# A change to a kernel

A Trainium2 kernel in raw Bass. Each change is traced through the code before it is run; then its result is given, and at the end why.

## The inputs

From the reference program:

~~~python
kernel_name = 'mk_decoder_preln_d1_seqx_r4_a85ea0'
~~~

The reference program's inputs, by name, type and shape:

~~~text
x: float32 [16, 128, 256]
ctx_1024: float32 [16, 128, 256]
L0_attn_Wq: float32 [256, 1024]
L0_attn_Wk: float32 [256, 1024]
L0_attn_Wv: float32 [256, 1024]
L0_attn_Wr: float32 [1024, 256]
L0_xattn_w_q: float32 [256, 1024]
L0_xattn_w_k: float32 [256, 1024]
L0_xattn_w_v: float32 [256, 1024]
L0_xattn_w_o: float32 [1024, 256]
L0_ffn_w_in: float32 [1024, 256]
L0_ffn_w_out: float32 [256, 512]
L0_ffn_w1: float32 [1024, 256]
L0_ffn_w2: float32 [8, 256, 512]
L0_ffn_wg: float32 [2, 256]
L0_ffn_we: float32 [8, 256]
L0_ffn_gb: float32 [2]
L0_ffn_eb: float32 [8]
~~~

## The kernel

This version passes the check below. Parts that the changes do not touch are left out, as marked.

~~~python
from contextlib import ExitStack
import concourse.bass as bass
from concourse import mybir
F32 = mybir.dt.float32
F32R = mybir.dt.float32r
ACT = mybir.ActivationFunctionType
ALU = mybir.AluOpType
AX = mybir.AxisListType
P = 128
B, S, D = 16, 128, 256
HEADS, HD = 16, 64
INNER = HEADS * HD
# ... lines 13 to 15 left out
NG = GROUPS + NE
# ... lines 17 to 21 left out
TPG = 4
GT = TPG * P
NGRP = B // TPG
KT = D // P
PAIRS = HEADS // 2
# ... lines 27 to 36 left out
BUFS = 3
HSLOTS = 12
def build(nc, x, ctxT, wq, wk, wv, wr, xq, xk, xv, xr, w1, win, wout, w2, wgate, bgate, out):
    ctx = ExitStack()
    with ctx:
# ... lines 42 to 49 left out
        ident = sb("ident", [P, P])
# ... lines 51 to 60 left out
        psS, psW, psT, psA = ps("psS"), ps("psW"), ps("psT"), ps("psA")
# ... lines 62 to 72 left out
        zT_mm, z_hi, z_lo = sem("zT_mm"), sem("z_hi"), sem("z_lo")
        qk_mm, q_copied, k_copied = sem("qk_mm"), sem("q_copied"), sem("k_copied")
        v_mm, v_copied = sem("v_mm"), sem("v_copied")
        s_seen = sem("s_seen")
        s_mm, min_done, exp_done, recip_done, prob_done = (
            sem("s_mm"), sem("min_done"), sem("exp_done"), sem("recip_done"), sem("prob_done"))
        pT_mm, pT0_copied, pT1_copied = sem("pT_mm"), sem("pT0_copied"), sem("pT1_copied")
        oT_mm, oT_hi, oT_lo = sem("oT_mm"), sem("oT_hi"), sem("oT_lo")
        proj_mm, res_done = sem("proj_mm"), sem("res_done")
        gate_mm, gate_biased, gate_T, gate_copied, gate_step, gate_exp = (
# ... lines 83 to 100 left out
        def flat(ap):
            return ap.rearrange("p a b -> p (a b)")
# ... lines 103 to 106 left out
        def product(o, lhs, rhs, start, stop, **kw):
            (lh, ll), (rh, rl) = lhs, rhs
            nc.tensor.matmul(o, lh, rl, start=start, stop=False, **kw)
            nc.tensor.matmul(o, lh, rh, start=False, stop=False, **kw)
            return nc.tensor.matmul(o, ll, rh, start=False, stop=stop, **kw)
        def ln_stats(dve, g, row_g, loaded=()):
            for t in range(TPG):
                if loaded:
                    dve.wait_ge(loaded[t], 16)
                nc.vector.bn_stats(bnst[:, t, :], row_tile(row_g, t)).then_inc(bn_done, 1)
            dve.wait_ge(bn_done, (g + 1) * TPG)
            dve.sem_inc(bn_seen, 1)
            for t in range(TPG):
                nc.vector.bn_aggr(mv[:, t, :], bnst[:, t, :]).then_inc(mv_done, 1)
        def ln_rows(dve, g, row_g):
            dve.wait_ge(rstd_done, g + 1)
            if not (isinstance(g, int) and g == 0):
                dve.wait_ge(zT_mm, g * KT)
            for t in range(TPG):
                nc.vector.tensor_scalar(z[:, t, :], row_tile(row_g, t), mv[:, t, 0:1], rstd[:, t:t + 1],
                                        ALU.subtract, ALU.mult).then_inc(z_done, 1)
# ... lines 128 to 132 left out
        def ln_rows_pool(pool, g, row_g, tiles):
            if 0 in tiles:
                pool.wait_ge(rstd_done, g + 1)
                pool.wait_ge(zT_mm, g * KT)
                pool.sem_inc(rstd_seen, 1)
            for t in tiles:
                nc.gpsimd.tensor_tensor(z[:, t, :], row_tile(row_g, t), mv[:, t, 0:1].broadcast_to([P, D]),
                                        ALU.subtract).then_inc(z_centred, 1)
            pool.wait_ge(z_centred, g * TPG + tiles[-1] + 1 - TPG)
# ... lines 142 to 163 stand in the diff
            for i in range(2):
                half = flat(xres[:, bass.ds((G - sub * NGRP) * TPG + 2 * i, 2), :])
                r = nc.vector.tensor_tensor(half, psA[:, i, :], half, ALU.add)
            r.then_inc(res_done, 1)
        L0 = 2 * NGRP
        ORDER = (1, 2, 0, 3)
        def gate_logits(pe, n, z_g, bank):
            pe.wait_ge(z_lo, (n + L0 + 1) * KT)
            for k in range(KT):
                mm = product(psW[0:NG, bank, :], (gws[0][:, k, :], gws[1][:, k, :]), (z_g[0][:, k, :], z_g[1][:, k, :]),
                             k == 0, k == KT - 1)
            mm.then_inc(gate_mm, 1)
        def gate_bias(act, n, dst, bank):
            act.wait_ge(gate_mm, n + 1)
            nc.scalar.activation(dst[0:NG, :], psW[0:NG, bank, :], ACT.Identity, bias=gbias[:, 0:1]).then_inc(gate_biased, 1)
        def gate_transposes(pe, n, src):
            pe.wait_ge(gate_biased, n + 1)
            for t in range(TPG):
                c = (ORDER[n] * TPG + t) * NG
                tr = nc.tensor.transpose(psW[:, 1, c:c + NG], src[0:NG, t * P:(t + 1) * P], ident[0:NG, 0:NG])
            tr.then_inc(gate_T, 1)
# ... lines 185 to 188 left out
        w1s = [sb(f"w1_{n}", [P, KT, 2 * HID], F32R) for n in ("hi", "lo")]
        graw = sb("graw", [P, KT, NG])
        gbias = sb("gbias", [NG, 1])
        gws = [sb(f"gw_{n}", [P, KT, NG], F32R) for n in ("hi", "lo")]
# ... lines 193 to 200 left out
        def wait_lo(eng, name):
            before = PIECES[:PIECES.index(name) + 1]
            by_pool = sum(n in BY_POOL for n in before)
            if name in BY_POOL:
                eng.wait_ge(w_lo_pool, by_pool)
            else:
                eng.wait_ge(w_lo, len(before) - by_pool)
# ... lines 208 to 216 left out
        def weights_lo(dve, n, dst, hi, scale=1.0):
            dve.wait_ge(w_hi, n + 1)
            nc.vector.scalar_tensor_tensor(dst, piece(n, dst.shape), scale, hi.bitcast(F32),
                                           ALU.mult, ALU.subtract).then_inc(w_lo, 1)
        def weights_lo_pool(pool, n, dst, hi):
            pool.wait_ge(w_hi, n + 1)
            nc.gpsimd.tensor_tensor(dst, piece(n, dst.shape), hi.bitcast(F32), ALU.subtract).then_inc(w_lo_pool, 1)
# ... lines 224 to 226 left out
        z_of = {1: z1, 2: z2, 0: (zhi, zlo)}
# ... lines 228 to 232 left out
        before = sb("before", [P, P], F32R)
# ... lines 234 to 244 left out
        with att:
            def ab(name, shape, dt=F32):
                return sb(name, shape, dt, att)
# ... lines 248 to 252 left out
            chi = ab("chi", [P, KT, GT], F32R)
            clo = ab("clo", [P, KT, GT], F32R)
            q = ab("q", [P, GT])
# ... lines 256 to 266 stand in the diff
            def columns(w, src, c, scale):
                return (k_rows(src)[:, :, c], wh[w][:, :, c], wl[w][:, :, c], scale)
# ... lines 269 to 278 left out
            pieces += [(k_rows(w1)[:, :, c], w1s[0][:, :, c], w1s[1][:, :, c], 1.0) for c in (lower, upper)]
            pieces += [(k_rows(win), wq_hi[:], wq_lo[:], 1.0)]
            late_sources = [k_rows(wout)]
# ... lines 282 to 292 stand in the diff
            def swaps(G, j):
                return [(PIECES.index(n), n in BY_POOL) for n in SWAPS.get((G, j), ())] if isinstance(G, int) else []
            block = att.enter_context(nc.Block())
            @block.sync
            def _(sp):
# ... lines 298 to 312 left out
                sp.dma_start(hs.rearrange("(t p) d -> p t d", p=P),
                             above[:].unsqueeze(1).broadcast_to([P, NT, HID])).then_inc(slots_zero, 16)
# ... lines 315 to 327 left out
            def _(pool):
                nc.gpsimd.memset(ident[:], 0.0).then_inc(zeroed, 1)
# ... lines 330 to 339 left out
                def step(G, j, after):
                    s = G * PAIRS + j
# ... lines 342 to 349 stand in the diff
                        nc.gpsimd.tensor_tensor(flat(clo[:]), flat(craw), flat(chi[:]).bitcast(F32),
                                                ALU.subtract).then_inc(c_lo, 1)
                    if j == LN_AT:
# ... lines 353 to 359 stand in the diff
                        ln_rows_pool(pool, G + 1, G + 1 - after * NGRP, range(t, t + 2))
                    for n, by_pool in swaps(G, j):
                        _, hi, lo, _ = pieces[n]
                        if by_pool:
                            weights_lo_pool(pool, n, lo, hi)
# ... lines 365 to 398 left out
            def _(act):
# ... lines 400 to 403 left out
                def split_context(cg):
                    act.wait_ge(ctx_in, (cg + 1) * 16)
                    nc.scalar.activation(flat(chi[:]), flat(craw), ACT.Copy).then_inc(c_hi, 1)
                def q_copy(G, j):
                    act.wait_ge(qk_mm, 2 * (G * PAIRS + j) + 1)
                    nc.scalar.activation(q[:], psW[:, Q, :], ACT.Copy).then_inc(q_copied, 1)
                def v_copy(G, half, t, bank):
# ... lines 411 to 453 stand in the diff
                        _, hi, _, scale = pieces[n]
                        weights_hi(act, n, hi, scale)
                    if isinstance(G, int) and (G, j) == GATE_AT:
                        act.wait_ge(gate_in, 32)
                        nc.scalar.activation(gws[0][:], graw[:], ACT.Copy).then_inc(g_hi, 1)
# ... lines 459 to 472 stand in the diff
                    for j in range(PEEL, PAIRS):
                        step(G, j, 0)
# ... lines 475 to 480 left out
                with act.Fori(NGRP, 2 * NGRP - 1) as G:
                    for j in range(PEEL, PAIRS):
                        step(G, j, 1)
                    for j in range(PEEL):
                        step(G + 1, j, 1)
# ... lines 486 to 515 stand in the diff
                            dve.sem_inc(s_seen, 1)
                            for n in range(TPG):
                                sc = psS[:, i, n * P:(n + 1) * P]
                                m = nc.vector.tensor_tensor_reduce(sc, sc, mask[:], 1.0, LARGE, ALU.add, ALU.min,
                                                                   nmin[:, i * TPG + n:i * TPG + n + 1])
                        else:
# ... lines 522 to 534 stand in the diff
                        ln_stats(dve, G + 1, row_g)
# ... lines 536 to 557 stand in the diff
                            weights_lo(dve, n, lo, hi, scale)
                    if isinstance(G, int) and (G, j) == GATE_AT:
                        dve.wait_ge(g_hi, 1)
                        nc.vector.tensor_tensor(gws[1][:], graw[:], gws[0][:].bitcast(F32),
                                                ALU.subtract).then_inc(g_lo, 1)
                def first_lo(n):
                    weights_lo(dve, n, pieces[n][2], pieces[n][1], pieces[n][3])
                dve.sem_inc(res_done, 1)
# ... lines 566 to 575 stand in the diff
                for g in range(1, NGRP):
                    dve.wait_ge(x_in[g - 1], 16)
# ... lines 578 to 586 left out
                with dve.Fori(NGRP, 2 * NGRP - 1) as G:
                    for j in range(PEEL, PAIRS):
                        step(G, j, 1, causal=False)
                    for j in range(PEEL):
# ... lines 591 to 606 stand in the diff
                        g = G + j // PAIRS
# ... lines 608 to 628 stand in the diff
                    c = slice(half * HC, (half + 1) * HC)
                    r = slice(t * P, (t + 1) * P)
                    for k in range(KT):
# ... lines 632 to 645 stand in the diff
                    if not first:
                        pe.wait_ge(exp_done, 2 * s)
                    for b in range(TPG):
                        c = slice(b * P, (b + 1) * P)
                        for h, r in enumerate(head_rows):
                            mm = nc.tensor.matmul(psS[:, h, c], q[r, c], kt[r, c], start=True, stop=True,
# ... lines 652 to 734 stand in the diff
                    for j in range(PEEL, PAIRS):
                        step(0, G, j, 0)
# ... lines 737 to 742 left out
                with pe.Fori(NGRP, 2 * NGRP - 1) as G:
                    for j in range(PEEL, PAIRS):
                        step(1, G, j, 1)
                    for j in range(PEEL):
# ... lines 747 to 769 stand in the diff
            def fb(name, shape, dt=F32):
                return sb(name, shape, dt, ffn)
            wouts = hi_lo("wout", [P, HT, D], ffn)
# ... lines 773 to 775 left out
            zs = [z_of[0], z_of[1], z_of[2], z3]
# ... lines 777 to 819 left out
            Y_BANKS = [psT[:, 0, 0:D], psT[:, 1, 0:D], psW[:, 1, 0:D]]
# ... lines 821 to 833 left out
            ROUND = (range(0, 3 * TPG), range(3 * TPG, B))
# ... lines 835 to 885 left out
            def _(act):
# ... lines 887 to 894 left out
                def split(name):
# ... lines 896 to 899 left out
                    nc.scalar.activation(hids[0][:, m, :], silu[:, u % 2, :], ACT.Copy).then_inc(h_hi, 1)
                def w2_hi_part(i):
                    k, c = W2_PARTS[i]
                    act.wait_ge(w2_in[k], 16)
                    nc.scalar.activation(w2s[0][:, k, c], w2s[1][:, k, c].bitcast(F32), ACT.Copy).then_inc(w2_hi, 1)
                def exps(r):
                    tiles = slice(ROUND[r][0], ROUND[r][-1] + 1)
                    act.wait_ge(gate_step, r * GSTEPS + 4)
                    nc.scalar.activation(flat(probs[:, tiles, :]), flat(logits[:, tiles, :]), ACT.Exp).then_inc(gate_exp, 1)
                    act.preload_act_table(ACT.Silu)
# ... lines 910 to 916 stand in the diff
                unit(3)
                unit(4)
                act.preload_act_table(ACT.Exp)
# ... lines 920 to 936 left out
                def expert_hi(i):
# ... lines 938 to 940 left out
                    nc.scalar.activation(flat(hT(0, i)), T_BANKS[i % BUFS], ACT.Copy).then_inc(hT_hi, 1)
                def copy_rows(i):
# ... lines 943 to 945 left out
                    nc.scalar.activation(y_rows(i), Y_BANKS[i % BUFS], ACT.Copy).then_inc(y_copied, 1)
# ... lines 947 to 958 left out
            def _(dve):
# ... lines 960 to 969 left out
                def of_round(r):
                    tiles = slice(ROUND[r][0], ROUND[r][-1] + 1)
                    by_group = [t[:, tiles, GROUPS:NG].rearrange("p t (g e) -> p t g e", g=GROUPS) for t in (logits, probs)]
                    return tiles, logits[:, tiles, 0:GROUPS], by_group[0], probs[:, tiles, 0:GROUPS], by_group[1]
                def gate_maxima(r):
                    tiles, lg, le, _, _ = of_round(r)
# ... lines 976 to 981 left out
                def gate_ranks(r, between=None):
                    tiles, _, _, pg, pe4 = of_round(r)
# ... lines 984 to 1031 left out
                def logits_copy(r):
                    dve.wait_ge(gate_T, (NGRP - 1, NGRP)[r])
                    first, behind = ROUND[r][0], ROUND[r][-1] + 1
                    nc.vector.tensor_copy(flat(logits[:, first:behind, :]),
                                          psW[:, 1, first * NG:behind * NG]).then_inc(gate_copied, 1)
                def unit(u):
                    name = UNITS[u]
                    dve.wait_ge(silu_done, u + 1)
                    if name[0] == "H":
                        T = int(name[1:])
# ... lines 1042 to 1049 left out
                def split(name):
# ... lines 1051 to 1105 left out
                def add_shared(g):
# ... lines 1107 to 1110 left out
                    for i in range(2):
                        half = flat(xres[:, g * TPG + 2 * i:g * TPG + 2 * i + 2, :])
                        nc.vector.tensor_tensor(half, psA[:, i, :], half, ALU.add).then_inc(shared_added, 1)
                def add_routed(i):
                    T = OUT_ORDER[i]
# ... lines 1116 to 1125 left out
                dve.wait_ge(res_done, L0 + 1)
                ln_stats(dve, 3 + L0, 3)
                unit(0)
                logits_copy(0)
# ... lines 1130 to 1136 stand in the diff
                gate_ranks(0, between=3)
                logits_copy(1)
# ... lines 1139 to 1164 left out
                for i in range(NT):
                    dve.wait_ge(hT_hi, i + 1)
                    nc.vector.tensor_tensor(flat(hT(1, i)), T_BANKS[i % BUFS], flat(hT(0, i)).bitcast(F32),
                                            ALU.subtract).then_inc(hT_lo, 1)
# ... lines 1169 to 1186 left out
            def _(pe):
                def unit(name):
# ... lines 1189 to 1195 stand in the diff
                        pe.wait_ge(y_copied, NT)
                    if name[0] == "H":
                        T = int(name[1:])
                        for half in range(2):
                            for k in range(KT):
                                mm = token_half(pair, zs[T // TPG], T % TPG, half, k)
                    else:
# ... lines 1203 to 1205 left out
                        for half in range(2):
                            c = slice(half * HID + m * P, half * HID + (m + 1) * P)
                            for k in range(KT):
                                mm = product(pair[:, half, :], (wins[0][:, k, c], wins[1][:, k, c]),
                                             (zs[g][0][:, k, :], zs[g][1][:, k, :]), k == 0, k == KT - 1)
                    mm.then_inc(ab_mm, 1)
                def shared_out(g):
# ... lines 1213 to 1216 left out
                    else:
                        pe.wait_ge(res_done, L0 + 1)
                    for k in range(HT):
                        pe.wait_ge(h_lo, n * HT + k + 1)
                        for t in range(TPG):
                            r = slice(t * P, (t + 1) * P)
                            mm = product(psA[:, t // 2, (t % 2) * D:(t % 2 + 1) * D], (hids[0][:, k, r], hids[1][:, k, r]),
                                         (wouts[0][:, k, :], wouts[1][:, k, :]), k == 0 and t % 2 == 0, k == HT - 1,
                                         skip_group_check=True)
                    mm.then_inc(shared_mm, 1)
                def slot_counts():
# ... lines 1228 to 1230 left out
                    for t in range(B):
                        mm = nc.tensor.matmul(slots_ps[:, t + 1:B + 1, :], ones[:],
                                              sel[:, t, :].unsqueeze(1).broadcast_to([P, B - t, NE]), start=False,
                                              stop=t == B - 1, skip_group_check=True)
                    mm.then_inc(slot_mm, 1)
# ... lines 1236 to 1242 stand in the diff
                gate_transposes(pe, 3, logitsT)
                unit("H9")
# ... lines 1245 to 1262 left out
                def offset_of(i):
                    return pe.value_load(offsets[0:1, i:i + 1], min_val=0, max_val=(NE - 1) * D)
                def expert(i, offset):
                    pe.wait_ge(hT_lo, i + 1)
                    if i >= BUFS:
                        pe.wait_ge(y_copied, i - BUFS + 1)
                    for k in range(HT):
                        mm = product(Y_BANKS[i % BUFS], (hT(0, i)[:, k, :], hT(1, i)[:, k, :]),
                                     tuple(w[:, k, bass.ds(offset, D)] for w in w2s), k == 0, k == HT - 1)
                    mm.then_inc(y_mm, 1)
                pe.wait_ge(h_done, BEHIND)
                pe.wait_ge(experts_known, 1)
                pe.wait_ge(w2_lo, len(W2_PARTS))
# ... lines 1276 to 1285 stand in the diff
                        shared_out(0)
                    if name == "S20":
# ... lines 1288 to 1316 left out
~~~

## The check

Each version is built for the chip and then run in the instruction-level simulator with its race detector on. The run must end, and the outputs must be finite and agree with the reference within bounds. A version can fail by a data race, a semaphore race, a deadlock, NaN or inf, wrong values, a read of memory that it has not written, or a refusal by the build. The simulator fills memory that was never written with NaN and refuses most reads of bytes that still belong to an earlier tile. The race detector takes semaphore waits and drains, with what follows from them, as order. Queue order serves between TensorE's matmuls and transposes, except in the row-tile case below; on another engine it does not order a compute instruction's write after an earlier compute instruction's read, whatever the distance. It also counts as data races, when nothing orders them, two engines on one PSUM bank and 32-partition quadrant, reads included; two matmuls from different row tiles of one tiling mode into one bank and quadrant; and two Pool instructions in which different Q7 cores both read or both write the same 16 partitions, the cores being counted from each operand's start partition. A wait on an engine's compute instruction covers its earlier compute instructions. Most reads of SBUF or PSUM bytes last written under another tensor's name are refused, padding included.

## Change 1, to the kernel above

~~~diff
--- before.py
+++ after.py
@@ -142,22 +142,26 @@
             for t in tiles:
                 nc.gpsimd.tensor_tensor(z[:, t, :], z[:, t, :], rstd[:, t:t + 1].broadcast_to([P, D]),
                                         ALU.mult).then_inc(z_done, 1)
-        def z_transposes(pe, g, banks):
+        Z_MIXED = ((1, psT[:, 0, :]), (0, psW[:, 0, :]))
+        Z_FIRST = ((1, psW[:, 0, :]), (0, psT[:, 0, :]))
+        Z_IN_T = ((1, psT[:, 0, :]), (0, psT[:, 1, :]))
+        Z_IN_W = ((1, psW[:, 0, :]), (0, psW[:, 1, :]))
+        def z_transposes(pe, g, halves):
             pe.wait_ge(z_done, (g + 1) * TPG)
-            for k in range(KT):
+            for k, bank in halves:
                 for t in range(TPG):
-                    mm = nc.tensor.transpose(banks[:, k, t * P:(t + 1) * P], z[:, t, k * P:(k + 1) * P], ident[:])
+                    mm = nc.tensor.transpose(bank[:, t * P:(t + 1) * P], z[:, t, k * P:(k + 1) * P], ident[:])
                 mm.then_inc(zT_mm, 1)
-        def z_split_hi(act, g, banks, hi=None):
+        def z_split_hi(act, g, halves, hi=None):
             hi = zhi if hi is None else hi
-            for k in range(KT):
-                act.wait_ge(zT_mm, g * KT + k + 1)
-                nc.scalar.activation(hi[:, k, :], banks[:, k, :], ACT.Copy).then_inc(z_hi, 1)
-        def z_split_lo(dve, g, banks, split=None):
+            for n, (k, bank) in enumerate(halves):
+                act.wait_ge(zT_mm, g * KT + n + 1)
+                nc.scalar.activation(hi[:, k, :], bank, ACT.Copy).then_inc(z_hi, 1)
+        def z_split_lo(dve, g, halves, split=None):
             hi, lo = split or (zhi, zlo)
-            for k in range(KT):
-                dve.wait_ge(z_hi, g * KT + k + 1)
-                nc.vector.tensor_tensor(lo[:, k, :], banks[:, k, :], hi[:, k, :].bitcast(F32),
+            for n, (k, bank) in enumerate(halves):
+                dve.wait_ge(z_hi, g * KT + n + 1)
+                nc.vector.tensor_tensor(lo[:, k, :], bank, hi[:, k, :].bitcast(F32),
                                         ALU.subtract).then_inc(z_lo, 1)
         def residual(dve, G, sub):
             dve.wait_ge(proj_mm, (G + 1) * PAIRS)
@@ -256,11 +260,11 @@
             kt = ab("kt", [P, GT])
             v = ab("v", [P, TPG, INNER])
             nmin = ab("nmin", [P, TPG * 2])
-            prob = ab("prob", [P, TPG * 2, P])
+            prob = [ab(f"prob{n}", [P, TPG * 2, P]) for n in range(2)]
             psums = ab("psums", [P, TPG * 2])
-            rsum = ab("rsum", [P, TPG * 2])
+            rsum = [ab(f"rsum{n}", [P, TPG * 2]) for n in range(2)]
             pT = ab("pT", [P, 2, GT])
-            oT = [ab(f"oT_{n}", [P, 2, TPG, P], F32R) for n in ("hi", "lo")]
+            oT = [ab(f"oT_{n}", [P, TPG, P], F32R) for n in ("hi", "lo")]
             Q, K, V = 0, 1, 2
             HC, HP = INNER // 2, PAIRS // 2
             lower, upper = slice(0, HC), slice(HC, INNER)
@@ -282,11 +286,13 @@
             SWAPS = {(0, 0): ("wq upper", "wr lower"), (0, 1): ("wk upper",), (0, 2): ("wr upper",),
                      (NGRP - 1, 3): ("xq lower",), (NGRP - 1, 4): ("xk lower",), (NGRP - 1, 5): ("xv lower",),
                      (NGRP - 1, 7): ("xv upper",), (NGRP, 0): ("xr lower", "xq upper"), (NGRP, 1): ("xk upper",),
-                     (NGRP, 2): ("xr upper",), (2 * NGRP - 1, 3): ("w1 lower",), (2 * NGRP - 1, 5): ("w1 upper",)}
+                     (NGRP, 3): ("xr upper",), (2 * NGRP - 1, 3): ("w1 lower",), (2 * NGRP - 1, 5): ("w1 upper",)}
             assert len(pieces) == PIECES.index("wout")
             STEPS = 2 * NGRP * PAIRS
             PEEL = 3
             LN_AT = PEEL
+            V_AT = 2
+            ZT_AT = PAIRS - 2
             GATE_AT = (2 * NGRP - 1, 4)
             N_CONST = 4
             head_rows = [slice(h * HD, (h + 1) * HD) for h in range(2)]
@@ -342,8 +348,8 @@
                     for i in range(2):
                         pool.wait_ge(recip_done, 2 * s + i + 1)
                         r = slice(i * TPG, (i + 1) * TPG)
-                        nc.gpsimd.tensor_tensor(prob[:, r, :], prob[:, r, :],
-                                                rsum[:, r].unsqueeze(2).broadcast_to([P, TPG, P]),
+                        nc.gpsimd.tensor_tensor(prob[j % 2][:, r, :], prob[j % 2][:, r, :],
+                                                rsum[j % 2][:, r].unsqueeze(2).broadcast_to([P, TPG, P]),
                                                 ALU.mult).then_inc(prob_done, 1)
                     if j == PAIRS - 2 and after == 1:
                         pool.wait_ge(c_hi, G + 2 - NGRP)
@@ -353,7 +359,7 @@
                         ln_scale(pool, G + 1)
                     if after == 2 and j == LN_AT + 1:
                         ln_scale(pool, L0 + 1)
-                    if after == 2 and j == PAIRS - 2:
+                    if after == 2 and j == PAIRS - 1:
                         ln_scale(pool, L0 + 2)
                     if after < 2 and j in (LN_AT + 1, LN_AT + 2):
                         t = (j - LN_AT - 1) * 2
@@ -411,43 +417,45 @@
                     act.wait_ge(v_mm, G * 2 * TPG + half * TPG + t + 1)
                     nc.scalar.activation(v[:, t, half * HC:(half + 1) * HC], psW[:, bank, :], ACT.Copy).then_inc(v_copied, 1)
                 def pT_copy(s):
-                    act.wait_ge(pT_mm, 2 * s - 1)
+                    act.wait_ge(pT_mm, 2 * s + 1)
                     nc.scalar.activation(pT[:, 0, :], psT[:, 0, :], ACT.Copy).then_inc(pT0_copied, 1)
-                def oT_split(s, parity):
-                    act.wait_ge(oT_mm, s)
-                    nc.scalar.activation(flat(oT[0][:, parity, :, :]), psT[:, 1, :], ACT.Copy).then_inc(oT_hi, 1)
-                def step(G, j, after, depth=2):
+                def oT_split(s):
+                    act.wait_ge(oT_mm, s + 1)
+                    nc.scalar.activation(flat(oT[0][:]), psW[:, 1, :], ACT.Copy).then_inc(oT_hi, 1)
+                def step(G, j, after, depth=3):
                     s = G * PAIRS + j
+                    if depth > 2:
+                        oT_split(s - 3)
                     if depth > 1:
-                        oT_split(s - 1, j % 2)
-                    if depth > 0:
-                        pT_copy(s)
+                        pT_copy(s - 2)
                     for i in range(2):
                         act.wait_ge(min_done, 2 * s + i + 1)
-                        if depth > 0:
-                            act.wait_ge(pT_mm, 2 * s + i - 1)
+                        if i == 0 and depth > 1:
+                            act.wait_ge(pT_mm, 2 * (s - 1))
                         for n in range(i * TPG, (i + 1) * TPG):
-                            e = nc.scalar.activation(prob[:, n, :], flat(psS[:])[:, n * P:(n + 1) * P], ACT.Exp,
+                            e = nc.scalar.activation(prob[j % 2][:, n, :], flat(psS[:])[:, n * P:(n + 1) * P], ACT.Exp,
                                                      bias=nmin[:, n:n + 1], scale=-1.0, accum_out=psums[:, n:n + 1])
                         e.then_inc(exp_done, 1)
                         if i == 0 and (j + 1 < PAIRS or after < 2):
                             q_copy(G, j + 1)
                         elif i == 0:
                             gate_bias(act, 0, q, 0)
-                            gate_bias(act, 1, kt, 1)
                     if j == PAIRS - 2 and after == 1:
                         act.wait_ge(qk_mm, 2 * (s + 2))
                         split_context(G + 1 - NGRP)
-                    if 1 <= j <= TPG:
-                        v_copy(G, 1, j - 1, 0)
-                    if after < 2 and j == PAIRS - 2:
-                        z_split_hi(act, G + 1, psW)
-                    if after == 2 and j >= PAIRS - 3:
-                        n = j - (PAIRS - 3)
-                        z_split_hi(act, L0 + n, psW, z_of[ORDER[n]][0])
+                    if depth < 2:
+                        for t in (2 * j, 2 * j + 1):
+                            v_copy(0, 0, t, (t + 1) % 2)
+                    if V_AT <= j < V_AT + TPG:
+                        v_copy(G, 1, j - V_AT, 0)
+                    if after < 2 and j == ZT_AT:
+                        z_split_hi(act, G + 1, Z_MIXED)
+                    if after == 2 and j >= ZT_AT:
+                        n = j - ZT_AT
+                        z_split_hi(act, L0 + n, (Z_MIXED, Z_IN_T)[n], z_of[ORDER[n]][0])
                     if j == PAIRS - 1 and after < 2:
                         for t in range(TPG):
-                            v_copy(G + 1, 0, t, t % 2)
+                            v_copy(G + 1, 0, t, (t + 1) % 2)
                     for n, _ in swaps(G, j):
                         if n == N_ATT - 1:
                             act.wait_ge(proj_mm, NGRP * PAIRS)
@@ -459,14 +467,11 @@
                 def first_hi(n):
                     weights_hi(act, n, pieces[n][1], pieces[n][3])
                 first_hi(Q)
-                z_split_hi(act, 0, psW)
+                z_split_hi(act, 0, Z_FIRST)
                 first_hi(K)
+                q_copy(0, 0)
                 first_hi(V)
-                q_copy(0, 0)
-                for t in range(TPG):
-                    v_copy(0, 0, t, t % 2)
-                    if t == 0:
-                        first_hi(3)
+                first_hi(3)
                 for j in range(PEEL):
                     step(0, j, 0, depth=j)
                 with act.Fori(0, NGRP - 1) as G:
@@ -486,30 +491,34 @@
                 for j in range(PEEL, PAIRS):
                     step(2 * NGRP - 1, j, 2)
                 act.preload_act_table(ACT.Silu)
-                oT_split(STEPS - 1, 0)
-                pT_copy(STEPS)
+                oT_split(STEPS - 3)
+                pT_copy(STEPS - 2)
+                gate_bias(act, 1, kt, 0)
+                oT_split(STEPS - 2)
+                pT_copy(STEPS - 1)
                 act.wait_ge(qk_mm, 2 * STEPS)
                 weights_hi(act, N_ATT + 2, wq_hi[:])
+                oT_split(STEPS - 1)
+                z_split_hi(act, L0 + 2, Z_IN_T, z_of[ORDER[2]][0])
                 gate_bias(act, 2, logitsT, 0)
-                oT_split(STEPS, 1)
             @block.vector
             def _(dve):
                 def k_copy(G, j):
                     dve.wait_ge(qk_mm, 2 * (G * PAIRS + j) + 2)
                     nc.vector.tensor_copy(kt[:], psW[:, K, :]).then_inc(k_copied, 1)
                 def pT_copy(s):
-                    dve.wait_ge(pT_mm, 2 * s)
+                    dve.wait_ge(pT_mm, 2 * s + 2)
                     nc.vector.tensor_copy(pT[:, 1, :], psT[:, 1, :]).then_inc(pT1_copied, 1)
-                def oT_split(s, parity):
-                    dve.wait_ge(oT_hi, s)
-                    nc.vector.tensor_tensor(flat(oT[1][:, parity, :, :]), psT[:, 1, :],
-                                            flat(oT[0][:, parity, :, :]).bitcast(F32), ALU.subtract).then_inc(oT_lo, 1)
-                def step(G, j, after, causal=True, depth=2, sub=0):
+                def oT_split(s):
+                    dve.wait_ge(oT_hi, s + 1)
+                    nc.vector.tensor_tensor(flat(oT[1][:]), psW[:, 1, :], flat(oT[0][:]).bitcast(F32),
+                                            ALU.subtract).then_inc(oT_lo, 1)
+                def step(G, j, after, causal=True, depth=3, sub=0):
                     s = G * PAIRS + j
                     row_g = G + 1 - after * NGRP
+                    if depth > 2:
+                        oT_split(s - 3)
                     for i in range(2):
-                        if i and depth > 1:
-                            oT_split(s - 1, j % 2)
                         dve.wait_ge(s_mm, 2 * s + i + 1)
                         r = slice(i * TPG, (i + 1) * TPG)
                         if causal:
@@ -522,13 +531,14 @@
                             m = nc.vector.tensor_reduce(nmin[:, r], psS[:, i, :].rearrange("p (n k) -> p n k", k=P),
                                                         AX.X, ALU.min)
                         m.then_inc(min_done, 1)
-                    if after == 2 and j >= LN_AT:
-                        n = {LN_AT: 0, LN_AT + 1: 1, PAIRS - 2: 2, PAIRS - 1: 3}.get(j, 0)
-                        if j > LN_AT and n:
-                            ln_rows(dve, L0 + n - 1, ORDER[n - 1])
+                    if depth > 1:
+                        pT_copy(s - 2)
+                    if after == 2:
+                        if j == LN_AT + 1:
+                            ln_rows(dve, L0, ORDER[0])
                         if j == LN_AT:
-                            dve.wait_ge(res_done, NGRP + ORDER[n] + 2)
-                            ln_stats(dve, L0 + n, ORDER[n])
+                            dve.wait_ge(res_done, NGRP + ORDER[0] + 2)
+                            ln_stats(dve, L0, ORDER[0])
                     elif j == LN_AT:
                         if after:
                             dve.wait_ge(res_done, (G + 2 - NGRP if isinstance(G, int) else NGRP) + 1)
@@ -536,22 +546,23 @@
                     for i in range(2):
                         dve.wait_ge(exp_done, 2 * s + i + 1)
                         r = slice(i * TPG, (i + 1) * TPG)
-                        nc.vector.reciprocal(rsum[:, r], psums[:, r]).then_inc(recip_done, 1)
+                        nc.vector.reciprocal(rsum[j % 2][:, r], psums[:, r]).then_inc(recip_done, 1)
                         if i == 0 and (j + 1 < PAIRS or after < 2):
                             k_copy(G, j + 1)
-                        if i == 0 and depth > 0:
-                            pT_copy(s)
-                    if after == 2 and j in (LN_AT + 1, PAIRS - 2):
-                        n = 1 if j == LN_AT + 1 else 2
-                        dve.wait_ge(res_done, NGRP + ORDER[n] + 2)
-                        ln_stats(dve, L0 + n, ORDER[n])
-                    if j == 1 and not (isinstance(G, int) and G == 0):
+                    if after == 2 and j == LN_AT + 1:
+                        dve.wait_ge(res_done, NGRP + ORDER[1] + 2)
+                        ln_stats(dve, L0 + 1, ORDER[1])
+                    if j == 2 and not (isinstance(G, int) and G == 0):
                         residual(dve, G - 1, sub)
-                    if after < 2 and j == PAIRS - 2:
-                        z_split_lo(dve, G + 1, psW)
-                    if after == 2 and j >= PAIRS - 3:
-                        n = j - (PAIRS - 3)
-                        z_split_lo(dve, L0 + n, psW, z_of[ORDER[n]])
+                    if after < 2 and j == ZT_AT:
+                        z_split_lo(dve, G + 1, Z_MIXED)
+                    if after == 2 and j >= ZT_AT:
+                        n = j - ZT_AT
+                        z_split_lo(dve, L0 + n, (Z_MIXED, Z_IN_T)[n], z_of[ORDER[n]])
+                        ln_rows(dve, L0 + n + 1, ORDER[n + 1])
+                        if n == 0:
+                            dve.wait_ge(res_done, NGRP + ORDER[2] + 2)
+                            ln_stats(dve, L0 + 2, ORDER[2])
                     for n, by_pool in swaps(G, j):
                         _, hi, lo, scale = pieces[n]
                         if not by_pool:
@@ -566,10 +577,10 @@
                 ln_stats(dve, 0, 0, x_first)
                 ln_rows(dve, 0, 0)
                 first_lo(Q)
-                z_split_lo(dve, 0, psW)
+                z_split_lo(dve, 0, Z_FIRST)
                 first_lo(K)
+                k_copy(0, 0)
                 first_lo(V)
-                k_copy(0, 0)
                 first_lo(3)
                 for j in range(PEEL):
                     step(0, j, 0, depth=j)
@@ -591,16 +602,19 @@
                         step(G + 1, j, 1, causal=False, sub=1)
                 for j in range(PEEL, PAIRS):
                     step(2 * NGRP - 1, j, 2, causal=False)
-                oT_split(STEPS - 1, 0)
-                pT_copy(STEPS)
+                oT_split(STEPS - 3)
+                pT_copy(STEPS - 2)
+                oT_split(STEPS - 2)
+                pT_copy(STEPS - 1)
                 weights_lo(dve, N_ATT + 2, wq_lo[:], wq_hi[:])
-                oT_split(STEPS, 1)
+                oT_split(STEPS - 1)
+                z_split_lo(dve, L0 + 2, Z_IN_T, z_of[ORDER[2]])
             @block.tensor
             def _(pe):
                 pe.wait_ge(consts, N_CONST)
                 for _ in range(WARM):
                     nc.tensor.matmul(psA[:, 0, 0:P], ident[:], ident[:], start=True, stop=True)
-                def qk_project(sub, G, j):
+                def qk_project(sub, G, j, v_behind=None, evacuated=None):
                     jj = j % PAIRS
                     sources = [(zhi, zlo), (chi, clo) if sub == 1 else (zhi, zlo)]
                     if jj == 0:
@@ -608,21 +622,21 @@
                     half = "lower" if jj < HP else "upper"
                     if jj % HP == 0:
                         wait_lo(pe, f"{'wx'[sub]}q {half}")
-                    if j == 1:
-                        pe.wait_ge(v_copied, G * 2 * TPG + TPG)
-                    elif 3 <= j <= TPG + 2:
-                        pe.wait_ge(v_copied, G * 2 * TPG + TPG + j - 2)
+                    if v_behind is not None:
+                        pe.wait_ge(v_copied, v_behind)
                     for n, (hi, lo) in enumerate(sources):
                         if n == K and jj % HP == 0:
                             wait_lo(pe, f"{'wx'[sub]}k {half}")
                             if sub == 1 and jj == 0:
                                 pe.wait_ge(c_lo, g + 1 - NGRP)
-                        for k in range(KT):
+                        if n == K and evacuated is not None:
+                            pe.wait_ge(oT_lo, evacuated)
+                        for i, k in enumerate((1, 0)):
                             if n == Q and jj == 0:
-                                pe.wait_ge(z_lo, g * KT + k + 1)
+                                pe.wait_ge(z_lo, g * KT + (KT if evacuated is not None else i + 1))
                             c = slice(jj * P, (jj + 1) * P)
                             mm = product(psW[:, n, :], (wh[n][:, k, c], wl[n][:, k, c]), (hi[:, k, :], lo[:, k, :]),
-                                         k == 0, k == KT - 1)
+                                         i == 0, i == KT - 1)
                         mm.then_inc(qk_mm, 1)
                 def v_project(sub, half, t, bank):
                     hi, lo = (chi, clo) if sub == 1 else (zhi, zlo)
@@ -632,14 +646,14 @@
                         mm = product(psW[:, bank, :], (hi[:, k, r], lo[:, k, r]), (wh[V][:, k, c], wl[V][:, k, c]),
                                      k == 0, k == KT - 1)
                     mm.then_inc(v_mm, 1)
-                def v_first_half(sub, G):
+                def v_first_half(sub, G, s, tiles=range(TPG)):
                     wait_lo(pe, f"{'wx'[sub]}v lower")
-                    for t in range(TPG):
-                        if t < 2:
-                            pe.wait_ge((q_copied, k_copied)[t], G * PAIRS + 1)
+                    for n, t in enumerate(tiles):
+                        if n < 2:
+                            pe.wait_ge((k_copied, q_copied)[n], s + 2)
                         else:
                             pe.wait_ge(v_copied, G * 2 * TPG + t - 1)
-                        v_project(sub, 0, t, t % 2)
+                        v_project(sub, 0, t, (t + 1) % 2)
                 def scores(s, first=False):
                     pe.wait_ge(q_copied, s + 1)
                     pe.wait_ge(k_copied, s + 1)
@@ -652,83 +666,87 @@
                                                   skip_group_check=True)
                             if b == TPG - 1:
                                 mm.then_inc(s_mm, 1)
-                def p_transposes(s, i, first=False):
-                    pe.wait_ge(prob_done, 2 * s + i - 1)
-                    if not first and i == 1:
-                        pe.wait_ge(oT_lo, s - 1)
-                    for n in range(TPG):
-                        mm = nc.tensor.transpose(psT[:, i, n * P:(n + 1) * P], prob[:, i * TPG + n, :], ident[:])
-                    mm.then_inc(pT_mm, 1)
+                def p_transposes(s, j):
+                    for i in range(2):
+                        for n in range(TPG):
+                            mm = nc.tensor.transpose(psT[:, i, n * P:(n + 1) * P], prob[j % 2][:, i * TPG + n, :], ident[:])
+                        mm.then_inc(pT_mm, 1)
                 def weighted_values(s, j):
-                    pe.wait_ge(pT0_copied, s)
-                    pe.wait_ge(pT1_copied, s)
+                    pe.wait_ge(pT0_copied, s + 1)
+                    pe.wait_ge(pT1_copied, s + 1)
                     for b in range(TPG):
                         keys = slice(b * P, (b + 1) * P)
                         for h, r in enumerate(head_rows):
                             c = slice(j * P + h * HD, j * P + (h + 1) * HD)
-                            mm = nc.tensor.matmul(psT[r, 1, keys], v[:, b, c], pT[:, h, keys], start=True, stop=True,
-                                                  skip_group_check=True)
+                            mm = nc.tensor.matmul(psW[r, 1, keys], v[:, b, c], pT[:, h, keys],
+                                                  start=True, stop=True, skip_group_check=True)
                     mm.then_inc(oT_mm, 1)
-                def out_project(j, parity):
+                def out_project(j):
                     for t in range(TPG):
-                        mm = product(psA[:, t // 2, (t % 2) * D:(t % 2 + 1) * D], tuple(o[:, parity, t, :] for o in oT),
+                        mm = product(psA[:, t // 2, (t % 2) * D:(t % 2 + 1) * D], tuple(o[:, t, :] for o in oT),
                                      (wo_hi[:, j, :], wo_lo[:, j, :]), j == 0 and t % 2 == 0, j == PAIRS - 1,
                                      skip_group_check=True)
                     mm.then_inc(proj_mm, 1)
-                def step(sub, G, j, after, depth=2):
+                def step(sub, G, j, after, depth=3):
                     s = G * PAIRS + j
+                    if depth > 1:
+                        pe.wait_ge(prob_done, 2 * (s - 1))
+                        if j == PAIRS - 1:
+                            pe.wait_ge(z_lo, (L0 if after == 2 else G + 1) * KT + 1)
                     scores(s, first=depth == 0)
-                    if depth > 0:
-                        p_transposes(s, 0)
-                    if j + 1 < PAIRS:
-                        if after == 2 and j == PAIRS - 2:
-                            pe.wait_ge(z_lo, (L0 + 1) * KT)
-                        qk_project(sub, G, j + 1)
-                    elif after < 2:
-                        qk_project(after, G, j + 1)
+                    if depth > 1:
+                        p_transposes(s - 2, j)
+                    evacuated = s - 2 if depth > 2 else None
+                    if j + 1 < PAIRS or after < 2:
+                        v_behind = None
+                        if depth == 1:
+                            v_behind = 2
+                        elif j == 0 and depth or depth == 2:
+                            v_behind = G * 2 * TPG + TPG
+                        elif V_AT < j <= V_AT + TPG:
+                            v_behind = G * 2 * TPG + TPG + j - V_AT
+                        qk_project(sub if j + 1 < PAIRS else after, G, j + 1, v_behind, evacuated)
                     else:
                         pe.wait_ge(gate_in, 32)
                         pe.wait_ge(g_lo, 1)
-                        pe.wait_ge(z_lo, (L0 + 2) * KT)
-                        for n in range(2):
-                            gate_logits(pe, n, z_of[ORDER[n]], n)
-                    if depth > 0:
-                        p_transposes(s, 1, first=depth == 1)
+                        gate_logits(pe, 0, z_of[ORDER[0]], 0)
+                    if j == ZT_AT:
+                        pe.wait_ge(q_copied, s + 2)
+                        pe.wait_ge(pT0_copied, s - 1)
+                        z_transposes(pe, L0 if after == 2 else G + 1, Z_MIXED)
+                    elif after == 2 and j == PAIRS - 1:
+                        pe.wait_ge(pT0_copied, s - 1)
+                        pe.wait_ge(pT1_copied, s - 1)
+                        z_transposes(pe, L0 + 1, Z_IN_T)
+                    if depth > 2:
+                        if j == 3:
+                            pe.wait_ge(res_done, G + 1)
+                            wait_lo(pe, f"{'wx'[sub]}r lower")
+                        if j == HP + 3:
+                            wait_lo(pe, f"{'wx'[sub]}r upper")
+                        pe.wait_ge(oT_lo, s - 2)
+                        out_project((j - 3) % PAIRS)
+                    if depth < 2:
+                        v_first_half(0, 0, s, (2 * j, 2 * j + 1))
+                    if V_AT <= j < V_AT + TPG:
+                        pe.wait_ge(q_copied, s + 2)
+                        if j == V_AT:
+                            wait_lo(pe, f"{'wx'[sub]}v upper")
+                        v_project(sub, 1, j - V_AT, 0)
+                    if j == PAIRS - 1 and after < 2:
+                        v_first_half(after, G + 1, s)
                     if depth > 1:
                         if j == 2:
-                            pe.wait_ge(res_done, G + 1)
-                            wait_lo(pe, f"{'wx'[sub]}r lower")
+                            pe.wait_ge(v_copied, G * 2 * TPG + TPG)
                         if j == HP + 2:
-                            wait_lo(pe, f"{'wx'[sub]}r upper")
-                        if after < 2 or j < PAIRS - 1:
-                            out_project((j - 2) % PAIRS, j % 2)
-                    if 1 <= j <= TPG:
-                        pe.wait_ge(q_copied, s + 2)
-                        if j == 1:
-                            wait_lo(pe, f"{'wx'[sub]}v upper")
-                        v_project(sub, 1, j - 1, 0)
-                    if j == PAIRS - 2 or after == 2 and j == PAIRS - 3:
-                        pe.wait_ge(q_copied, s + 2)
-                        pe.wait_ge(k_copied, s + 2)
-                    if after < 2 and j == PAIRS - 2:
-                        z_transposes(pe, G + 1, psW)
-                    if after == 2 and j >= PAIRS - 3:
-                        if j == PAIRS - 1:
-                            pe.wait_ge(gate_biased, 2)
-                        z_transposes(pe, L0 + j - (PAIRS - 3), psW)
-                    if j == PAIRS - 1 and after < 2:
-                        v_first_half(after, G + 1)
-                    if depth > 0:
-                        if j == 1:
-                            pe.wait_ge(v_copied, G * 2 * TPG + TPG)
-                        if j == HP + 1:
                             pe.wait_ge(v_copied, G * 2 * TPG + 2 * TPG)
-                        weighted_values(s, (j - 1) % PAIRS)
-                    if after == 2 and j == PAIRS - 1:
-                        out_project(j - 2, j % 2)
-                z_transposes(pe, 0, psW)
+                        if j + 1 < PAIRS:
+                            pe.wait_ge(k_copied, s + 2)
+                        elif after < 2:
+                            pe.wait_ge(v_copied, (G + 1) * 2 * TPG + TPG - 1)
+                        weighted_values(s - 2, (j - 2) % PAIRS)
+                z_transposes(pe, 0, Z_FIRST)
                 qk_project(0, 0, 0)
-                v_first_half(0, 0)
                 for j in range(PEEL):
                     step(0, 0, j, 0, depth=j)
                 with pe.Fori(0, NGRP - 1) as G:
@@ -747,23 +765,34 @@
                         step(1, G + 1, j, 1)
                 for j in range(PEEL, PAIRS):
                     step(1, 2 * NGRP - 1, j, 2)
-                p_transposes(STEPS, 0)
-                p_transposes(STEPS, 1)
-                out_project(PAIRS - 2, 0)
-                gate_logits(pe, 2, z_of[ORDER[2]], 0)
-                gate_transposes(pe, 0, q)
-                gate_transposes(pe, 1, kt)
+                pe.wait_ge(z_lo, (L0 + 2) * KT)
+                pe.wait_ge(prob_done, 2 * (STEPS - 1))
+                p_transposes(STEPS - 2, 0)
+                pe.wait_ge(gate_biased, 1)
+                gate_logits(pe, 1, z_of[ORDER[1]], 0)
+                pe.wait_ge(oT_lo, STEPS - 2)
+                out_project(PAIRS - 3)
+                weighted_values(STEPS - 2, PAIRS - 2)
+                pe.wait_ge(prob_done, 2 * STEPS)
+                p_transposes(STEPS - 1, 1)
                 wait_lo(pe, "w1 lower")
                 wait_lo(pe, "w1 upper")
                 pe.wait_ge(exp_done, 2 * STEPS)
                 for k in range(KT):
                     token_half(psS, z_of[ORDER[0]], 0, 0, k)
-                weighted_values(STEPS, PAIRS - 1)
+                pe.wait_ge(oT_lo, STEPS - 1)
+                out_project(PAIRS - 2)
+                weighted_values(STEPS - 1, PAIRS - 1)
+                z_transposes(pe, L0 + 2, Z_IN_T)
                 for k in range(KT):
                     mm = token_half(psS, z_of[ORDER[0]], 0, 1, k)
                 mm.then_inc(ab_mm, 1)
                 pe.wait_ge(oT_lo, STEPS)
-                out_project(PAIRS - 1, 1)
+                out_project(PAIRS - 1)
+                pe.wait_ge(gate_biased, 2)
+                gate_logits(pe, 2, z_of[ORDER[2]], 0)
+                gate_transposes(pe, 0, q)
+                gate_transposes(pe, 1, kt)
                 gate_transposes(pe, 2, logitsT)
         ffn = ExitStack()
         with ffn:
@@ -910,7 +939,7 @@
                 unit(0)
                 unit(1)
                 unit(2)
-                z_split_hi(act, 3 + L0, psW, zs[3][0])
+                z_split_hi(act, 3 + L0, Z_IN_W, zs[3][0])
                 act.preload_act_table(ACT.Exp)
                 exps(0)
                 gate_bias(act, 3, logitsT, 0)
@@ -1130,7 +1159,7 @@
                 ln_rows(dve, 3 + L0, 3)
                 unit(1)
                 unit(2)
-                z_split_lo(dve, 3 + L0, psW, zs[3])
+                z_split_lo(dve, 3 + L0, Z_IN_W, zs[3])
                 dve.wait_ge(gate_copied, 1)
                 dve.wait_ge(ffn_consts, 4)
                 gate_maxima(0)
@@ -1189,7 +1218,7 @@
                     u = UNITS.index(name)
                     pair = ABS[u % 2]
                     if u == 1:
-                        pe.wait_ge(oT_lo, STEPS)
+                        pe.wait_ge(z_lo, (L0 + 3) * KT)
                     if u >= 2:
                         pe.wait_ge(h_done, u - 1)
                     if u >= BEHIND:
@@ -1236,7 +1265,7 @@
                 unit("H5")
                 unit("H6")
                 pe.wait_ge(gate_copied, 1)
-                z_transposes(pe, L0 + 3, psW)
+                z_transposes(pe, L0 + 3, Z_IN_W)
                 unit("H7")
                 gate_logits(pe, 3, zs[3], 0)
                 unit("H8")
@@ -1276,10 +1305,9 @@
                 turn(0)
                 turn(1)
                 for i in range(NT):
-                    offset = offset_of(i)
                     if i + 2 < NT:
                         turn(i + 2)
-                    expert(i, offset)
+                    expert(i, offset_of(i))
                 for name in UNITS[BEHIND:]:
                     unit(name)
                     if name == "S10":
~~~

### Trace

1. Hunks in diff order.
 - z_transposes, z_split_hi and z_split_lo take (k, bank) lists over psT and psW banks; semaphores zT_mm, z_hi, z_lo.
 - prob and rsum become two buffers each; oT loses its parity axis.
 - SWAPS moves "xr upper" from (NGRP, 2) to (NGRP, 3); V_AT = 2 and ZT_AT = 6 are new.
 - Pool: prob and rsum are indexed by j % 2; one ln_scale moves to the last step.
 - ACT and DVE: pT_copy handles s-2, oT_split handles s-3 and reads psW bank 1; residual moves to j == 2.
 - PE: p_transposes and weighted_values handle s-2, out_project handles pair j-3; waits for "wr/xr lower" and "upper" move to j == 3 and j == 7.
 - Tails of ACT, DVE and PE, start order of q_copy/k_copy/first_hi, FFN z lists, and the place of offset_of change.

2. Start. z_transposes(0, Z_FIRST) puts k=1 in psW bank 0 and k=0 in psT bank 0. qk_project reads k=1 after z_lo>=1, when both splits of psW bank 0 are done, then k=0 after z_lo>=2. Q may therefore overwrite psW bank 0. Step 0 then projects pair 1 after q_copied>=1 and k_copied>=1, and v tiles 0 and 1 go to banks 1 and 0 after k_copied>=2 and q_copied>=2. Step 1 passes v_behind=2, so both banks are evacuated first. Step 2 waits v_copied>=4. These close.

3. Does prob[j % 2] get overwritten early? ACT at step s waits `pT_mm, 2 * (s - 1)`, met by p_transposes(s-2), which PE issued after `prob_done, 2 * (s - 1)`. At s=2 this is pT_mm>=2. The old values are consumed, and rsum of the same parity was read by Pool before that. DVE rewrites rsum only after exp_done of step s, which follows. PAIRS=8 is even, so parity continues over groups. The single psums is safe: ACT waits min_done of s, and that DVE instruction comes behind the reciprocals of s-1.

4. psW bank 1 holds K, lower v tiles and oT. At middle step s=12 (j=4): K waits oT_lo>=10, posted by DVE's split of step 9, after ACT's read. weighted_values(10) waits k_copied>=14, so K of pair 5 is out. At j=7, v tiles go to banks 1,0,1,0 and weighted_values waits for three copies, including tile 2 in bank 1. The next step waits all four by v_behind. Closed.

5. pT and oT single buffers. pT_copy(s-2) waits for transposes that PE issued behind weighted_values(s-3), the previous reader. oT_split(s-3) waits oT_mm>=s-2, which lies behind out_project of the previous pair; PE had waited oT_lo for that one. Both close, TensorE matmuls completing in program order as the Trainium skill's TensorE page states.

6. z at j=6: PE waits q_copied>=s+2 and pT0_copied>=s-1, then writes psT bank 0 and psW bank 0. Step 7 waits z_lo for the first half before refilling psT bank 0, and its Q projection waits for the full KT. Closed.

7. residual for group G-1 runs at j=2, where out_project((2-3)%8)=pair 7 completes the group. PE restarts psA at j=3 after res_done>=G+1. Initial increment 1 plus G residuals gives G+1. Closed.

8. SWAPS. The swap of wo upper must follow the use of pair 7, now at step (NGRP, 2). NGRP = 16/4 = 4, so the new key is (4, 3). Is there a step call with integer G=4 and j=3? The selector is
 `return [...] if isinstance(G, int) else []`.
 PEEL is 3. The second loop on ACT is `with act.Fori(NGRP, 2 * NGRP - 1) as G:` with `for j in range(PEEL, PAIRS): step(G, j, 1)`. So pair 3 of group 4 is the first step in that loop's first trip, where G is the loop's run-time value. swaps returns the empty list there. The DVE loop has the same bounds, and the one traced body also serves G=4,5,6. The old key (4, 2) lay below PEEL, hence in the peeled part before the loop; the lines of that part are left out, but a loop that starts at group 4, j=3 leaves (4, 3) to no peeled call. The tail calls use G = 2*NGRP-1 = 7. The keys (3,3) to (3,7), (4,0), (4,1), (7,3) and (7,5) all fit the peeled ranges; (4, 3) alone does not.

9. Does another line convert "xr upper"? The printed first_hi and first_lo calls cover Q, K, V and 3 only. Four first pieces plus wq upper, wr lower, wk upper, wr upper make eight; the x side adds eight, with "xr upper" the last attention piece. It is also the one guarded by `if n == N_ATT - 1`, inside the swaps loop, which is now never reached for it. The piece's lo increment, whether to w_lo or w_lo_pool, is not produced at this point.

10. Who waits for it? PE step has `if j == HP + 3: wait_lo(pe, f"{'wx'[sub]}r upper")`. HP=4, so j=7, sub=1, G=4 in the loop's first trip. wait_lo counts all pieces up to and including "xr upper" in that piece's class. The increment of that piece is missing, and the next swap on any engine is (7, 3), "w1 lower", after the loop. Could the later piece fill the count? ACT, DVE and Pool must finish groups 4 to 6 first. PE has not issued its out_project at step (4,7), nor weighted_values there, so ACT's oT_split in step (5,0) waits for oT_mm>=s-2, and DVE waits for oT_hi. The engines stop behind PE. Even past that, weights_lo waits `w_hi, n + 1`, whose count would lack one.

11. Remaining places. In the tail, p_transposes(62, 0) and (63, 1) match j=6 and 7; gate 1 goes to bank 0 after gate_biased>=1; Z_IN_T for L0+1 waits both pT copies of s-2. offset_of moves behind turn(i+2), changing only when the PE register is loaded. None of this is met before group 4, step 7.

12. Forecast: buffer reuse and bank sharing close up to the second half. The certain fault, on every schedule, is the swap of "xr upper" keyed to a step that exists only inside a run-time loop, so PE waits for ever in wait_lo at step (NGRP, 7). That is expected to show as a deadlock.

Verdict before the run: it deadlocks (chance of passing: 4 in 100).

### Result

The version deadlocked.

~~~text
DeadlockException: Deadlock detected!
simulate(): machine quiescent with 8 timeline(s) still parked — deadlock:
  Core 0: PL waits for DVE, DVE waits for ACT, ACT waits for PE, PE waits for PL.
  The program has branches, so an instruction said to be still to come may never run.
  Core 0: PL is stuck at I-507 (TensorTensor, kernel.py:351): recip_done (Sem143) is 80 and must be >= 81. DVE I-2269 (Reciprocal, kernel.py:549) adds 1 on each pass of its loop, and DVE is stuck in that loop at I-2391; 25 more instructions would add to it.
  Core 0: DVE is stuck at I-2391 (TensorTensor, kernel.py:514): oT_hi (Sem149) is 37 and must be >= 38. ACT I-1134 (Activation, kernel.py:424) adds 1 on each pass of its loop, and ACT is stuck in that loop at I-1314; 15 more instructions would add to it.
  Core 0: ACT is stuck at I-1314 (Activation, kernel.py:418): v_mm (Sem137) is 40 and must be >= 41. PE I-4076 (Matmult, kernel.py:111) adds 1 on each pass of its loop, and PE is stuck in that loop at I-4360; 10 more instructions would add to it.
  Core 0: PE is stuck at I-4360 (EventSemaphore, just before kernel.py:109): w_lo_pool (Sem118) is 6 and must be >= 7. PL I-547 (TensorTensor, kernel.py:227) would add 1, but comes 17 instructions after I-507, where PL is stuck.
  Core 0: SP is stuck at I-97 (DMACopy, kernel.py:327): c_lo (Sem122) is 2 and must be >= 3. PL I-487 (TensorTensor, kernel.py:356) adds 1 on each pass of its loop, and PL is stuck in that loop at I-507.
~~~

## Trying a fix

Steps 8 to 10 found it: `(NGRP, 3)` meets only a run-time `G`. PE's I-4360 waits for w_lo_pool 7 and sees 6; Pool's I-547 lies behind I-507. The swap needs a peeled step. `(NGRP, 2)` suffices, since PE projects pair 7 there and `proj_mm` guards the overwrite.

~~~diff
--- before.py
+++ after.py
@@ -287,5 +287,5 @@
                      (NGRP - 1, 3): ("xq lower",), (NGRP - 1, 4): ("xk lower",), (NGRP - 1, 5): ("xv lower",),
                      (NGRP - 1, 7): ("xv upper",), (NGRP, 0): ("xr lower", "xq upper"), (NGRP, 1): ("xk upper",),
-                     (NGRP, 3): ("xr upper",), (2 * NGRP - 1, 3): ("w1 lower",), (2 * NGRP - 1, 5): ("w1 upper",)}
+                     (NGRP, 2): ("xr upper",), (2 * NGRP - 1, 3): ("w1 lower",), (2 * NGRP - 1, 5): ("w1 upper",)}
             assert len(pieces) == PIECES.index("wout")
             STEPS = 2 * NGRP * PAIRS
~~~

The key meets a peeled step again, so all three engines convert the piece. ACT's wait for proj_mm 32 is met by `out_project(7)` in PE's same step, which needs only oT_lo from the start of DVE's step, so no cycle forms. Pool's and DVE's low halves follow w_hi. Groups 5 to 7 and the new tail have not run yet; their bank and count order recounts cleanly, but left-out lines keep some risk. Chance of passing: 88 in 100.

The patched version passed the check.

The pass confirms that the new key restores the missing count. The patch cures the fault and gives up only the change's one-step delay of this swap. The forecast's "all three engines convert the piece" is false: ACT makes the high part and Pool the low; PE stood on `w_lo_pool`, which `wait_lo` takes only for a name in `BY_POOL`, so DVE has no part in this piece. "needs only oT_lo" is false too, as PE's step first waits `prob_done, 2 * (s - 1)`. That `proj_mm` guards this piece rests on left-out lists. The patched version was not run on a chip.

## Why change 1 failed

The rule is in the code: `swaps` returns an empty list for any G that is not a Python integer. Before the change the key `(NGRP, 2)` lay below `PEEL`, so its step was traced outside the loop. A chip would hang too: the Trainium skill's page on debugging hangs lists unsatisfiable semaphore waits as a cause (not run).

The trace in hindsight. The forecast was right. Step 8 decided it: the selector drops key (4, 3), and the patched version differs only in that key.

Step 10 is false in one place: "ACT's oT_split in step (5,0) waits for oT_mm>=s-2". ACT never gets there. It stops in step (4, 7) at `v_copy` for group 5, which needs `v_mm` = 5 * 8 + 1 = 41. DVE is the engine that stands at `oT_split` in step (5, 0), with `oT_hi` >= 40 - 3 + 1 = 38.

Step 9's "the last attention piece", and its link to `N_ATT - 1`, rested on the left-out lists. Step 8's placing of the old key relied on left-out peeled lines, which the passing result supports. That result also bears out the buffer and bank findings of steps 2 to 7.

To carry over. When a table keyed by (group, step) drives code only for Python-integer groups, check each moved key against the peeled and looped ranges. A key whose step is traced only inside a `Fori`, with a run-time `G`, emits nothing, and a later semaphore wait on its count can hang.
